# Filler transposes placed in the tensor engine's first-batch schedule, and the PSUM columns they write

A Trainium2 kernel in raw Bass, reviewed for correctness before it was run.

## The reference

~~~python
import numpy as np
import jax
import jax.numpy as jnp
def _softmax(x, axis=-1):
    return jax.nn.softmax(x, axis=axis)
def _gelu(x):
    return jax.nn.gelu(x, approximate=True)
def _silu(x):
    return jax.nn.silu(x)
def _sigmoid(x):
    return jax.nn.sigmoid(x)
def _layernorm(x, axis=-1, eps=1e-05):
    m = jnp.mean(x, axis=axis, keepdims=True)
    v = jnp.var(x, axis=axis, keepdims=True)
    return (x - m) / jnp.sqrt(v + eps)
def _scatter_add(tgt, idx, src, axis=0):
    return tgt.at[idx].add(src)
def _segment_sum(src, seg, n):
    return jax.ops.segment_sum(src, seg, n)
kernel_name = 'mk_prb_d1_jaxref_r8_bd2c1e'
def setup_inputs(seed: int=0):
    np.random.seed(seed)
    _w = jnp.asarray
    def _L0_attn_setup():
        import jax, jax.numpy as jnp
        import numpy as np
        D_MODEL = 128
        N_HEADS = 16
        D_HEAD = 64
        VAR_EPS = 1e-05
        INIT_RANGE = 0.02
        B, S = (2, 256)
        def _layernorm(x, w, b):
            mean = jnp.mean(x, axis=-1, keepdims=True)
            var = jnp.var(x, axis=-1, keepdims=True)
            norm = (x - mean) / jnp.sqrt(var + VAR_EPS)
            return norm * w + b
        key = jax.random.key(seed)
        ks = jax.random.split(key, 6)
        resid_stream = jax.random.normal(ks[0], (B, S, D_MODEL), dtype=jnp.float32)
        attn_mask = jnp.ones((B, S), dtype=jnp.int32)
        W_q = jax.random.normal(ks[1], (N_HEADS, D_MODEL, D_HEAD), dtype=jnp.float32) * INIT_RANGE
        W_k = jax.random.normal(ks[2], (N_HEADS, D_MODEL, D_HEAD), dtype=jnp.float32) * INIT_RANGE
        W_v = jax.random.normal(ks[3], (N_HEADS, D_MODEL, D_HEAD), dtype=jnp.float32) * INIT_RANGE
        W_o = jax.random.normal(ks[4], (N_HEADS, D_HEAD, D_MODEL), dtype=jnp.float32) * INIT_RANGE
        b_q = jnp.zeros((N_HEADS, D_HEAD), dtype=jnp.float32)
        b_k = jnp.zeros((N_HEADS, D_HEAD), dtype=jnp.float32)
        b_v = jnp.zeros((N_HEADS, D_HEAD), dtype=jnp.float32)
        b_o = jnp.zeros((D_MODEL,), dtype=jnp.float32)
        ln_w = jnp.ones((D_MODEL,), dtype=jnp.float32)
        ln_b = jnp.zeros((D_MODEL,), dtype=jnp.float32)
        return dict(resid_stream=resid_stream, attn_mask=attn_mask, W_q=W_q, W_k=W_k, W_v=W_v, W_o=W_o, b_q=b_q, b_k=b_k, b_v=b_v, b_o=b_o, ln_w=ln_w, ln_b=ln_b)
    _L0_attn_in = _L0_attn_setup()
    def _L0_ffn_setup():
        import jax, jax.numpy as jnp
        import numpy as np
        EPS = 1e-05
        def _quantize(W):
            gamma = jnp.mean(jnp.abs(W))
            return jnp.clip(jnp.round(W / (gamma + EPS)), -1.0, 1.0)
        key = jax.random.key(seed)
        k_x, k_w1, k_b1, k_w2, k_b2 = jax.random.split(key, 5)
        n_embd = 128
        d_ff = 4 * n_embd
        B, S = (4, 512)
        bound1 = 1.0 / np.sqrt(n_embd)
        bound2 = 1.0 / np.sqrt(d_ff)
        x = jax.random.normal(k_x, (B, S, n_embd), dtype=jnp.float32)
        W1 = jax.random.uniform(k_w1, (d_ff, n_embd), jnp.float32, -bound1, bound1)
        b1 = jax.random.uniform(k_b1, (d_ff,), jnp.float32, -bound1, bound1)
        W2 = jax.random.uniform(k_w2, (n_embd, d_ff), jnp.float32, -bound2, bound2)
        b2 = jax.random.uniform(k_b2, (n_embd,), jnp.float32, -bound2, bound2)
        return {'x': x, 'W1': W1, 'b1': b1, 'W2': W2, 'b2': b2}
    _L0_ffn_in = _L0_ffn_setup()
    _d = {'L0_attn_resid_stream': _L0_attn_in['resid_stream'], 'L0_attn_attn_mask': _L0_attn_in['attn_mask'], 'L0_attn_W_q': _L0_attn_in['W_q'], 'L0_attn_W_k': _L0_attn_in['W_k'], 'L0_attn_W_v': _L0_attn_in['W_v'], 'L0_attn_W_o': _L0_attn_in['W_o'], 'L0_attn_b_q': _L0_attn_in['b_q'], 'L0_attn_b_k': _L0_attn_in['b_k'], 'L0_attn_b_v': _L0_attn_in['b_v'], 'L0_attn_b_o': _L0_attn_in['b_o'], 'L0_attn_ln_w': _L0_attn_in['ln_w'], 'L0_attn_ln_b': _L0_attn_in['ln_b'], 'L0_ffn_W1': _L0_ffn_in['W1'], 'L0_ffn_b1': _L0_ffn_in['b1'], 'L0_ffn_W2': _L0_ffn_in['W2'], 'L0_ffn_b2': _L0_ffn_in['b2']}
    _x0 = _d['L0_attn_resid_stream']
    _d['L0_attn_resid_stream'] = jax.random.normal(jax.random.fold_in(jax.random.key(seed), 1), (8, 256, 128), dtype=_x0.dtype)
    del _x0
    return _d
def reference(L0_attn_resid_stream, L0_attn_attn_mask, L0_attn_W_q, L0_attn_W_k, L0_attn_W_v, L0_attn_W_o, L0_attn_b_q, L0_attn_b_k, L0_attn_b_v, L0_attn_b_o, L0_attn_ln_w, L0_attn_ln_b, L0_ffn_W1, L0_ffn_b1, L0_ffn_W2, L0_ffn_b2):
    def _L0_attn_ref(resid_stream, attn_mask, W_q, W_k, W_v, W_o, b_q, b_k, b_v, b_o, ln_w, ln_b):
        import jax, jax.numpy as jnp
        import numpy as np
        D_MODEL = 128
        N_HEADS = 16
        D_HEAD = 64
        VAR_EPS = 1e-05
        INIT_RANGE = 0.02
        B, S = (2, 256)
        def _layernorm(x, w, b):
            mean = jnp.mean(x, axis=-1, keepdims=True)
            var = jnp.var(x, axis=-1, keepdims=True)
            norm = (x - mean) / jnp.sqrt(var + VAR_EPS)
            return norm * w + b
        x = _layernorm(resid_stream, ln_w, ln_b)
        q = jnp.einsum('bsd,hde->bshe', x, W_q) + b_q
        k = jnp.einsum('bsd,hde->bshe', x, W_k) + b_k
        v = jnp.einsum('bsd,hde->bshe', x, W_v) + b_v
        scale = D_HEAD ** (-0.5)
        scores = jnp.einsum('bqhe,bkhe->bhqk', q, k) * scale
        sq, sk = (scores.shape[-2], scores.shape[-1])
        causal = jnp.tril(jnp.ones((sq, sk), dtype=bool))
        scores = jnp.where(causal, scores, -jnp.inf)
        pattern = jax.nn.softmax(scores, axis=-1)
        z = jnp.einsum('bhqk,bkhe->bqhe', pattern, v)
        attn_out = jnp.einsum('bqhe,hed->bqd', z, W_o) + b_o
        return attn_out
    def _L0_ffn_ref(x, W1, b1, W2, b2):
        import jax, jax.numpy as jnp
        import numpy as np
        EPS = 1e-05
        def _quantize(W):
            gamma = jnp.mean(jnp.abs(W))
            return jnp.clip(jnp.round(W / (gamma + EPS)), -1.0, 1.0)
        Wq1 = _quantize(W1)
        Wq2 = _quantize(W2)
        h = jax.nn.relu(jnp.einsum('bsd,fd->bsf', x, Wq1) + b1)
        out = jnp.einsum('bsf,df->bsd', h, Wq2) + b2
        return out
    x = L0_attn_resid_stream
    xn = _layernorm(x, axis=-1)
    x = x + _L0_attn_ref(xn, L0_attn_attn_mask, L0_attn_W_q, L0_attn_W_k, L0_attn_W_v, L0_attn_W_o, L0_attn_b_q, L0_attn_b_k, L0_attn_b_v, L0_attn_b_o, L0_attn_ln_w, L0_attn_ln_b) + _L0_ffn_ref(xn, L0_ffn_W1, L0_ffn_b1, L0_ffn_W2, L0_ffn_b2)
    return x
_drawn_inputs = setup_inputs
def setup_inputs(seed=0):
    import zlib
    import numpy as np
    out = dict(_drawn_inputs(seed))
    spreads = {'L0_attn_b_q': (0.0, 0.8),
     'L0_attn_b_k': (0.0, 2.0),
     'L0_attn_b_v': (0.0, 2.0),
     'L0_attn_b_o': (0.0, 2.0),
     'L0_attn_ln_w': (1.0, 0.6),
     'L0_attn_ln_b': (0.0, 0.8)}
    factors = {'L0_attn_W_q': 8.0,
     'L0_attn_W_k': 8.0,
     'L0_attn_W_v': 8.0,
     'L0_attn_W_o': 8.0,
     'L0_ffn_b1': 8.0,
     'L0_ffn_b2': 200.0}
    for name, (base, spread) in spreads.items():
        noise = np.random.default_rng([zlib.crc32(name.encode()), seed]).standard_normal(out[name].shape)
        drawn = base * np.exp(spread * noise) if base else spread * noise
        out[name] = jnp.asarray(drawn.astype(out[name].dtype))
    for name, factor in factors.items():
        out[name] = (out[name] * factor).astype(out[name].dtype)
    return out
~~~

## The kernel before

This version passed the check below.

Parts that the change does not touch are left out, as marked.

~~~python
import numpy as np
import concourse.bass as bass
from concourse import mybir
from contextlib import ExitStack
F32 = mybir.dt.float32
F32R = mybir.dt.float32r
ACT = mybir.ActivationFunctionType
ALU = mybir.AluOpType
P = 128
B, S, D = 8, 256, 128
H, E = 16, 64
FF = 512
EPS = 1e-5
PAIRS = H // 2
TILES = S // P
NT = B * TILES
FC = FF // P
SCALE = E ** -0.5
MASKED = -3.0e38
HALF = [slice(0, H * E // 2), slice(H * E // 2, H * E)]
PARTS = [("q", slice(0, 2 * P)), ("k", slice(0, 2 * P)), ("q", slice(2 * P, 4 * P)), ("k", slice(2 * P, 4 * P)),
         ("v", HALF[0]), ("q", HALF[1]), ("k", HALF[1]), ("v", HALF[1])]
NBUF = 8
DUOS = PAIRS // 2
QB = 32
QT = P // QB
BUSY = (12, 5)
PE_HEAD = ("xa:0 xb:1 pr0:1 pr1:2 pr2:3 pr3:1 xn:0 s0 s1 pr4:3 v0:0 pr5:2 v1:1 ta:0 pr6:3 s2 s3 f0:3 s4 s5 pr7:1 "
           "v2:3 v3:3 xh+:0 f1:2 s6 s7 z0:0 pr0+:1 pr1+:2 pr2+:3 pr3+:1 xn+:0 s0+")
PE_PLAN = ("z1-:2 s1 pr4:3 v0:0 pr5:2 v1:1 pr6:3 s2 s3 oa-:2 f0:3 z2-:1 z3-:0 s4 s5 pr7:1 v2:3 ob- v3:3 xh+:0 "
           "f1:2 s6 s7 z0:0 pr0+:1 pr1+:2 pr2+:3 pr3+:1 xn+:0 s0+")
PE_TAIL = ("s1 z1-:3 pr4:1 s2 pr5:2 s3 pr6:0 s4 v0:3 pr7:1 s5 z2-:0 s6 z3-:2 s7 oa-:1 v1:0 f0:2 ob- v2:3 f1:1 "
           "v3:0 z0:2 z1:3 z2:2 z3:1 oa:3 ob")
ACT_HEAD = ("wh0 wh1 wh2 xa wh3 wh4 pr0 pr1 xn pr2 e0 e1 pr3 aa wh5 oh pr4 e2 e3 pr5 pr6 e4 e5 e6 e7 f0 e8")
ACT_PLAN = ("pr7- e9- e10- e11- xh f1- e12- e13- z0- pr0 e14- pr1 e15- xn pr2 e0 z1- e1 pr3 pr4 e2 e3 pr5 pr6 e4 "
            "e5 e6 e7 z2- z3- f0 e8")
ACT_TAIL = ("pr7- e9- e10- e11- xh f1- e12- e13- z0- pr0 pr1 e14- e15- pr2 xn e0 pr3 e1 e2 z1- e3 pr4 e4 e5 e6 e7 "
            "pr5 e8 pr6 e9 pr7 e10 e11 z2- e12 e13 e14 e15 z3- f0 z0 f1 z1 z2 z3")
DVE_HEAD = ("lz nh wl0 wl1 wl2 xb wl3 xl m0 m1 xn m2 m3 v0 ln+ i0 th te0 te1 i1 m4 v1 m5 t0 i2 m6 m7 t1 t2 m8 m9 "
            "m10 i3 v2 m11 i4 t3 xh+ m12 m13 v3 m14 i5 i6 m15 z0 t4 t5 m0+ i7 t6")
DVE_PLAN = ("m1 xn z1- m2 t7- m3 v0 ln+ i0 i1 m4 v1 m5 t0 i2 m6 m7 t1 t2 z2- m8 z3- m9 m10 i3 v2 m11 o- i4 t3 xh+ "
            "m12 m13 v3 m14 i5 i6 m15 z0 t4 t5 m0+ i7 t6")
DVE_TAIL = ("m1 m2 m3 t7- i0 xn m4 m5 z1- m6 i1 m7 i2 t0 m8 i3 t1 m9 m10 t2 m11 i4 t3 m12 i5 m13 t4 m14 m15 i6 t5 "
            "z2- i7 z3- t6 v0 t7 o- v1 v2 v3 z0 z1 z2 z3 o")
POOL_HEAD = ("bo hs np vl0 g0 g1 vl1 ol p0 p1 p2 ln+ p3 xl+ p4 p5 p6 p7 h0 h1")
POOL_PLAN = ("p0 p1 p2 ln+ p3 xl+ p4 p5 p6 p7 h0 h1")
POOL_TAIL = ("p0 p1 p2 p3 p4 p5 p6 p7 h0 h1")
SP_HEAD = ("d0")
SP_PLAN = ("d1- d2- d3- d0 st-")
SP_TAIL = ("d1- d2- d3- d0 d1 d2 d3 st- st")
def steps(plan, batch):
    out = []
    for word in plan.split():
        name, _, bank = word.partition(":")
        off = {"-": -1, "+": 1}.get(name[-1], 0)
        name = name.rstrip("+-")
        kind = name.rstrip("0123456789")
        out.append((kind, int(name[len(kind):] or 0), batch + off, int(bank) if bank else None))
    return out
def whole(head, plan, tail):
    out = steps(head, 0)
    for batch in range(1, B - 1):
        out += steps(plan, batch)
    return out + steps(tail, B - 1)
PE_STEPS, ACT_STEPS, DVE_STEPS, POOL_STEPS, SP_STEPS = (
    whole(*plans) for plans in ((PE_HEAD, PE_PLAN, PE_TAIL), (ACT_HEAD, ACT_PLAN, ACT_TAIL),
                                (DVE_HEAD, DVE_PLAN, DVE_TAIL), (POOL_HEAD, POOL_PLAN, POOL_TAIL),
                                (SP_HEAD, SP_PLAN, SP_TAIL)))
BANK = {(kind, index, b): at for kind, index, b, at in PE_STEPS if at is not None}
def before_it():
    standing, out = {}, {}
    for kind, index, b, at in PE_STEPS:
        if at is not None:
            out[kind, index, b] = standing.get(at)
            standing[at] = (kind, index, b)
    return out
BEFORE = before_it()
def attention_ffn_kernel(nc, x, xT, w_q, w_k, w_v, w_o, w1T_in, w2T_in, columns, b_v, outT):
    ctx = ExitStack()
    with ctx:
        def sb(name, shape, dt=F32):
            return ctx.enter_context(nc.sbuf_tensor(name, shape, dt))
        def sem(name):
            return ctx.enter_context(nc.semaphore(name))
        ident = sb("ident", [P, P])
        ones = sb("ones", [P, P])
        causal = sb("causal", [P, S])
        causal_first = sb("causal_first", [P, P])
        wq_raw = sb("wq_raw", [P, H * E])
        wk_raw = sb("wk_raw", [P, H * E])
        wv_raw = sb("wv_raw", [P, H * E])
        raw = {"q": wq_raw, "k": wk_raw, "v": wv_raw}
        whi = {n: sb(f"w{n}_hi", [P, H * E], F32R) for n in "qkv"}
        wlo = {n: sb(f"w{n}_lo", [P, H * E], F32R) for n in "qkv"}
        wo = sb("wo", [P, PAIRS, D])
        wo_hi = sb("wo_hi", [P, PAIRS, D], F32R)
        wo_lo = sb("wo_lo", [P, PAIRS, D], F32R)
        w1T_raw = sb("w1T_raw", [D, FF])
        w2T_raw = sb("w2T_raw", [P, FC * D])
        w1T = sb("w1T", [D, FC, P], F32R)
        w2T = sb("w2T", [P, FC, D], F32R)
        abs_sum = sb("abs_sum", [P, 2])
        thr = sb("thr", [P, 2])
        nthr = sb("nthr", [P, 2])
        NVEC = 2 * PAIRS + FC + 4
        vecs = sb("vecs", [P, NVEC])
        BQ, BK, B1, LW, LB, BO, B2 = 0, PAIRS, 2 * PAIRS, *range(2 * PAIRS + FC, NVEC)
        bv_all = sb("bv_all", [P, H * E])
        out_bias = sb("out_bias", [D, 1])
        x_all = sb("x_all", [P, NT, D])
        stats = sb("stats", [P, TILES, 6])
        mv = sb("mv", [P, TILES, 2])
        spread = sb("spread", [P, 2 * TILES])
        rstd = sb("rstd", [P, 2 * TILES])
        power = sb("power", [P, 2 * TILES])
        xn_cur = sb("xn_cur", [P, TILES, D])
        xh_cur = sb("xh_cur", [P, TILES, D])
        xnT_hi = sb("xnT_hi", [D, S], F32R)
        xnT_lo = sb("xnT_lo", [D, S], F32R)
        x2T = sb("x2T", [D, S])
        x2T_hi = sb("x2T_hi", [D, S], F32R)
        x2T_lo = sb("x2T_lo", [D, S], F32R)
        qk = sb("qk", [P, NBUF, 2, S])
        v = sb("v", [P, TILES, H * E])
        hT = sb("hT", [P, FC, S])
        hT_hi = sb("hT_hi", [P, FC, S], F32R)
        hT_lo = sb("hT_lo", [P, FC, S], F32R)
        zT_hi = sb("zT_hi", [P, PAIRS, S], F32R)
        zT_lo = sb("zT_lo", [P, PAIRS, S], F32R)
        xT_cur = sb("xT_cur", [D, 2, S])
        out_sb = sb("out_sb", [D, 2, S])
        scratch = out_sb[:, :, :].rearrange("d n s -> d (n s)")
        W = S + P
        prob = sb("prob", [P, NBUF, 2, QT, 3, QB])
        blocks = sb("blocks", [P, DUOS, QT * 3, 2, 2, QB])
        pT = sb("pT", [P, DUOS, QT, 3, 2, 2, QB])
        neg_max = sb("neg_max", [P, NBUF, 4])
        slot_mark = sb("slot_mark", [P, NBUF])
        row_sum = sb("row_sum", [P, NBUF, 4])
        inv_sum = sb("inv_sum", [P, NBUF, 4])
        s_ps = ctx.enter_context(nc.psum_tensor("s_ps", [P, 2, 2, 512], F32))
        m_ps = ctx.enter_context(nc.psum_tensor("m_ps", [P, 4, 512], F32))
        x_in = [sem(f"x_in{n}") for n in range(3)]
        w_in = [sem(f"w_in{n}") for n in range(8)]
        xT_in = [sem(f"xT_in{n}") for n in range(2)]
        wo_in = sem("wo_in")
        w12_in = sem("w12_in")
        vec_in = sem("vec_in")
        bias_in = sem("bias_in")
        pT_in = [sem(f"pT_in{n}") for n in range(DUOS)]
        out_done = [sem(f"out_done{n}") for n in range(2)]
        xh_first_psd = sem("xh_first_in_psum")
        abs_total = sem("abs_total")
        pr_psd, v_psd, s_psd, z_psd, f_psd = (sem(f"{n}_in_psum") for n in ("pr", "v", "s", "z", "f"))
        o_psd, xh_psd, xn_psd = (sem(f"{n}_in_psum") for n in ("o", "xh", "xn"))
        w_hi_done = sem("w_hi_done")
        wo_hi_done = sem("wo_hi_done")
        act_chain = sem("act_chain")
        abs_ready = sem("abs_ready")
        qk_ready = sem("qk_ready")
        exp_done = sem("exp_done")
        z_hi = sem("z_hi")
        f_done = sem("f_done")
        xh_first_hi = sem("xh_first_hi")
        xh_hi = sem("xh_hi")
        xn_hi = sem("xn_hi")
        dve_chain = sem("dve_chain")
        w_lo_done = sem("w_lo_done")
        thr_ready = sem("thr_ready")
        tern_ready = sem("tern_ready")
        stats_done = sem("stats_done")
        mv_ready = sem("mv_ready")
        first_spread = sem("first_spread")
        xh_first = sem("xh_first")
# ... lines 175 to 251 left out
        def _(pool):
            nc.gpsimd.memset(ident[:, :], 0.0).then_inc(pool_chain, 1)
            nc.gpsimd.memset(ones[:, :], 1.0).then_inc(consts, 1)
            pool.wait_ge(pool_chain, 1)
            nc.gpsimd.affine_select(out=ident[:, :], in_=ident[:, :], compare_op=ALU.not_equal, fill=1.0,
                                    base=0, pattern=[[-1, P]], channel_multiplier=1).then_inc(consts, 1)
            nc.gpsimd.memset(power[:, :], -0.5).then_inc(pool_chain, 1)
# ... lines 259 to 361 left out
        def _(act):
# ... lines 363 to 376 left out
            def exponentials(b, pair, h):
                wait(act, max_ready, 2 * PAIRS * b + 2 * pair + h + 1)
                j = pair % NBUF
                nc.scalar.activation(prob[:, j, h, :, 1:3, :].rearrange("p j g k -> p g j k"),
                                     s_ps[:, pair % 2, h, 0:S].rearrange("p (g j k) -> p g j k", g=2, j=QT), ACT.Exp,
                                     bias=neg_max[:, j, h:h + 1], scale=-1.0, accum_out=row_sum[:, j, h:h + 1])
                nc.scalar.activation(prob[:, j, h, :, 0, :], s_ps[:, pair % 2, h, S:W].rearrange("p (j k) -> p j k", j=QT),
                                     ACT.Exp, bias=neg_max[:, j, 2 + h:3 + h], scale=-1.0,
                                     accum_out=row_sum[:, j, 2 + h:3 + h]).then_inc(exp_done, 1)
# ... lines 386 to 395 left out
            def first_heads_input():
                act.wait_ge(vec_in, 16)
                act.wait_ge(xh_first_psd, 1)
                nc.scalar.activation(x2T_hi[:, :], bank("xa", 0, 0)[:, 0:S], ACT.Identity, bias=vecs[:, LB:LB + 1],
                                     scale=vecs[:, LW:LW + 1]).then_inc(xh_first_hi, 1)
            def heads_input(b):
                wait(act, xh_psd, b)
                nc.scalar.activation(x2T_hi[:, :], bank("xh", 0, b)[:, 0:S], ACT.Identity, bias=vecs[:, LB:LB + 1],
                                     scale=vecs[:, LW:LW + 1]).then_inc(xh_hi, 1)
            def hidden_input(b):
                wait(act, xn_psd, b + 1)
                nc.scalar.activation(xnT_hi[:, :], bank("xn", 0, b)[:, 0:S], ACT.Copy).then_inc(xn_hi, 1)
            def prepare_ffn():
                act.wait_ge(w12_in, 32)
# ... lines 410 to 414 left out
            for kind, index, b, _ in ACT_STEPS:
# ... lines 416 to 421 left out
                elif kind == "f":
                    hidden(b, index)
                elif kind == "xh":
                    heads_input(b)
                elif kind == "xn":
                    hidden_input(b)
                elif kind == "xa":
                    first_heads_input()
                elif kind == "wh":
# ... lines 431 to 437 left out
        def _(dve):
            def low_part(n):
                name, cols = PARTS[n]
                dve.wait_ge(w_hi_done, n + 1)
                nc.vector.tensor_tensor(wlo[name][:, cols], raw[name][:, cols], whi[name][:, cols].bitcast(F32),
                                        ALU.subtract).then_inc(w_lo_done, 1)
            def thresholds():
                dve.wait_ge(abs_total, 1)
                nc.vector.tensor_scalar(thr[:, :], bank("ta", 0, 0)[:, 0:2], 0.5 / (FF * D), 0.5 * EPS, ALU.mult, ALU.add)\
                    .then_inc(thr_ready, 1)
                dve.wait_ge(thr_ready, 1)
                nc.vector.tensor_scalar(nthr[:, :], thr[:, :], -1.0, None, ALU.mult).then_inc(dve_chain, 1)
            def ternary(n):
                w = (w1T_raw, w2T_raw)[n][:, :]
                dst = (w1T[:, :, :].rearrange("d c p -> d (c p)"), w2T[:, :, :].rearrange("p c d -> p (c d)"))[n]
                dve.wait_ge(w12_in, 32)
                if n:
                    dve.wait_ge(tern_ready, 1)
                else:
                    dve.wait_ge(dve_chain, 1)
                nc.vector.tensor_scalar(scratch[:, :], w, nthr[:, n:n + 1], None, ALU.is_lt).then_inc(dve_chain, 1)
                dve.wait_ge(dve_chain, n + 2)
                nc.vector.scalar_tensor_tensor(out=dst, in0=w, scalar=thr[:, n:n + 1], in1=scratch[:, :],
                                               op0=ALU.is_gt, op1=ALU.subtract).then_inc(tern_ready, 1)
            def statistics(b):
                if b < len(x_in):
                    dve.wait_ge(x_in[b], 16)
                for t in range(TILES):
                    last = nc.vector.bn_stats(stats[:, t, :], x_all[:, b * TILES + t:b * TILES + t + 1, :]
                                              .rearrange("p a d -> p (a d)"))
                last.then_inc(stats_done, 1)
            def aggregate(b):
                wait(dve, stats_done, b + 1)
                for t in range(TILES):
                    last = nc.vector.bn_aggr(mv[:, t, :], stats[:, t, :])
                last.then_inc(mv_ready, 1)
            def maxima(b, pair, h):
                j = pair % NBUF
                if (b, pair, h) == (0, 0, 0):
                    dve.wait_ge(masks, 4)
                if h == 0:
                    wait(dve, s_psd, PAIRS * b + pair + 1)
                    nc.vector.tensor_copy(slot_mark[:, j:j + 1], causal[:, 0:1])
                for col, cols, mask in ((h, slice(0, S), causal[:, :]), (2 + h, slice(S, W), causal_first[:, :])):
                    sc = s_ps[:, pair % 2, h, cols]
                    last = nc.vector.tensor_tensor_reduce(out=sc, in0=sc, in1=mask, scale=-SCALE, scalar=-MASKED,
                                                          op0=ALU.add, op1=ALU.min, accum_out=neg_max[:, j, col:col + 1])
                last.then_inc(max_ready, 1)
            def inverse(b, pair):
                wait(dve, exp_done, 2 * PAIRS * b + 2 * pair + 2)
                j = pair % NBUF
                nc.vector.reciprocal(inv_sum[:, j, :], row_sum[:, j, :]).then_inc(inv_ready, 1)
            def turn_blocks(b, pair):
                wait(dve, prob_ready, PAIRS * b + pair + 1)
                duo, n = divmod(pair, 2)
                wait(dve, pT_in[duo], 16 * QT * b)
                nc.vector.transpose(blocks[:, duo, :, n, :, :], prob[:, pair % NBUF, :, :, :, :]
                                    .rearrange("p h j g k -> p (j g) h k")).then_inc(turned, 1)
            def low_heads(b, duo):
                wait(dve, z_hi, PAIRS // 2 * b + duo + 1)
                both = slice(2 * duo, 2 * duo + 2)
                nc.vector.tensor_tensor(zT_lo[:, both, :], halves("z", duo, b), zT_hi[:, both, :].bitcast(F32),
                                        ALU.subtract).then_inc(z_lo, 1)
            def values(b, n):
                half, t = divmod(n, TILES)
                if (b, n) == (0, 0):
                    dve.wait_ge(bias_in, 16)
                wait(dve, v_psd, 4 * b + n + 1)
                nc.vector.tensor_tensor(v[:, t, HALF[half]], bank("v", n, b), bv_all[:, HALF[half]], ALU.add).then_inc(v_done, 1)
            def output(b):
                if b == 0:
                    dve.wait_ge(out_bias_ready, 1)
                wait(dve, o_psd, b + 1)
                dve.wait_ge(xT_in[b % 2], 16 * (b // 2 + 1))
                wait(dve, out_done[b % 2], 16 * (b // 2))
                nc.vector.scalar_tensor_tensor(out=out_sb[:, b % 2, :], in0=bank("oa", 0, b)[:, 0:S],
                                               scalar=out_bias[:, :], in1=xT_cur[:, b % 2, :], op0=ALU.add, op1=ALU.add)\
                    .then_inc(o_done, 1)
            def first_heads_spread():
                wait(dve, mv_ready, 1)
                nc.vector.tensor_scalar(spread[:, TILES:2 * TILES], mv[:, :, 1], 1.0 + EPS, EPS * EPS, ALU.mult, ALU.add)\
                    .then_inc(first_spread, 1)
            def first_heads_norm():
                dve.wait_ge(rstd_first, 1)
                for t in range(TILES):
                    nc.vector.tensor_scalar(xh_cur[:, t:t + 1, :], x_all[:, t:t + 1, :], mv[:, t, 0:1],
                                            rstd[:, TILES + t:TILES + t + 1], ALU.subtract, ALU.mult).then_inc(xh_first, 1)
            def first_heads_input():
                dve.wait_ge(vec_in, 16)
                dve.wait_ge(xh_first_psd, 2)
                nc.vector.tensor_scalar(x2T[:, :], bank("xb", 0, 0)[:, 0:S], vecs[:, LW:LW + 1], vecs[:, LB:LB + 1],
                                        ALU.mult, ALU.add).then_inc(x2_raw_first, 1)
            def heads_input(b):
                wait(dve, xh_hi, b)
                nc.vector.tensor_scalar(x2T[:, :], bank("xh", 0, b)[:, 0:S], vecs[:, LW:LW + 1], vecs[:, LB:LB + 1],
                                        ALU.mult, ALU.add).then_inc(x2_raw, 1)
            def first_low_input():
                wait(dve, x2_raw_first, 1)
                wait(dve, xh_first_hi, 1)
                nc.vector.tensor_tensor(x2T_lo[:, :], x2T[:, :], x2T_hi[:, :].bitcast(F32), ALU.subtract)\
                    .then_inc(x2_lo_first, 1)
            def hidden_input(b):
                wait(dve, xn_hi, b + 1)
                nc.vector.tensor_tensor(xnT_lo[:, :], bank("xn", 0, b)[:, 0:S], xnT_hi[:, :].bitcast(F32), ALU.subtract)\
                    .then_inc(xn_lo, 1)
            for kind, index, b, _ in DVE_STEPS:
                if kind == "m":
                    maxima(b, index // 2, index % 2)
                elif kind == "i":
                    inverse(b, index)
                elif kind == "t":
                    turn_blocks(b, index)
                elif kind == "z":
                    low_heads(b, index)
                elif kind == "v":
                    values(b, index)
                elif kind == "ln":
                    statistics(b)
                    aggregate(b)
                elif kind == "o":
                    output(b)
                elif kind == "xh":
                    heads_input(b)
                elif kind == "xn":
                    hidden_input(b)
                elif kind == "lz":
                    statistics(b)
                    aggregate(b)
                    first_heads_spread()
                elif kind == "xb":
                    first_heads_input()
                elif kind == "nh":
                    first_heads_norm()
                elif kind == "xl":
                    first_low_input()
                elif kind == "wl":
                    low_part(index)
                elif kind == "th":
                    thresholds()
                else:
                    ternary(index)
        @block.tensor
        def _(pe):
            pe.wait_ge(consts, 2)
            def stay_busy(n):
                for _ in range(n):
                    nc.tensor.transpose(s_ps[:, 1, 1, 0:P], ident[:, :], ident[:, :])
            stay_busy(BUSY[0])
            def wait_taken(step):
                if BEFORE[step] is None:
                    return
                kind, index, b = BEFORE[step]
                if kind == "pr":
                    wait(pe, qk_ready, PAIRS * b + index + 1)
                elif kind == "v":
                    wait(pe, v_done, 4 * b + index + 1)
                elif kind == "z":
                    wait(pe, z_lo, PAIRS // 2 * b + index + 1)
                elif kind == "f":
                    wait(pe, f_done, 2 * b + index + 1)
                elif kind == "oa":
                    wait(pe, o_done, b + 1)
                elif kind == "xa":
                    wait(pe, xh_first_hi, 1)
                elif kind == "xb":
                    wait(pe, x2_raw_first, 1)
                elif kind == "xh":
                    wait(pe, x2_raw, b)
                elif kind == "xn":
                    wait(pe, xn_lo, b + 1)
                else:
                    pe.wait_ge(thr_ready, 1)
            def wait_low_input(b):
                if b == 0:
                    pe.wait_ge(x2_lo_first, 1)
                else:
                    wait(pe, x2_lo, b)
            def project(b, pair):
                if pair == 0:
                    wait_low_input(b)
                if b == 0 and pair >= PAIRS // 2:
                    pe.wait_ge(late_lo, 2)
                elif b == 0 and pair > 0:
                    pe.wait_ge(w_lo_done, 2 + 2 * (pair // 2))
                cols = slice(pair * P, pair * P + P)
                for n, kind in enumerate("qk"):
                    dst = halves("pr", pair, b)[:, n, :]
                    if b == 0 and pair == 0:
                        pe.wait_ge(w_lo_done, n + 1)
                    nc.tensor.matmul(dst, wlo[kind][:, cols], x2T_hi[:, :], start=True, stop=False)
                    nc.tensor.matmul(dst, whi[kind][:, cols], x2T_hi[:, :], start=False, stop=False)
                    last = nc.tensor.matmul(dst, whi[kind][:, cols], x2T_lo[:, :], start=False, stop=True)
                last.then_inc(pr_psd, 1)
            def values(b, n):
                half, t = divmod(n, TILES)
                if n == 0:
                    wait_low_input(b)
                if b == 0:
                    pe.wait_ge(wv_lo_done, half + 1)
                toks, dst = slice(t * P, t * P + P), bank("v", n, b)
                nc.tensor.matmul(dst, x2T_lo[:, toks], whi["v"][:, HALF[half]], start=True, stop=False)
                nc.tensor.matmul(dst, x2T_hi[:, toks], wlo["v"][:, HALF[half]], start=False, stop=False)
                nc.tensor.matmul(dst, x2T_hi[:, toks], whi["v"][:, HALF[half]], start=False, stop=True).then_inc(v_psd, 1)
            def scores(b, pair):
                wait(pe, qk_ready, PAIRS * b + pair + 1)
                wait(pe, exp_done, 2 * PAIRS * b + 2 * (pair - 2) + 2)
                j, half, first_use = pair % NBUF, QB // 2, b == 0 and pair < 2
                def product(places, side, keys, at, h):
                    rows = slice(h * E, h * E + E)
                    return nc.tensor.matmul(at[side * E:side * E + E], qk[rows, j, 0, places], keys[rows], start=True, stop=True)
                k_tiles = qk[:, j, 1, :].rearrange("e (g j k) -> e g j k", g=TILES, j=QT)
                into = [s_ps[:, pair % 2, h, 0:W].rearrange("p (g j k) -> p g j k", g=3, j=QT) for h in range(2)]
                for h in range(2):
                    product(slice(2 * E, 3 * E), 0, k_tiles[:, 0:2, :, :], into[h][:, 0:2, :, :], h)
                for h in range(2):
                    product(slice(3 * E, 4 * E), 1, k_tiles[:, 0, :, :], into[h][:, 0, :, :], h)
                seen = slice(0, QB) if first_use else slice(half, QB)
                for h in range(2):
                    product(slice(3 * E, 4 * E), 1, k_tiles[:, 1, :, seen], into[h][:, 1, :, seen], h)
                for h in range(2):
                    product(slice(E, 2 * E), 1, k_tiles[:, 0, :, :], into[h][:, 2, :, :], h)
                seen = slice(0, QB) if first_use else slice(0, half)
                for h in range(2):
                    last = product(slice(0, E), 0, k_tiles[:, 0, :, seen], into[h][:, 2, :, seen], h)
                last.then_inc(s_psd, 1)
            def heads(b, duo):
                if duo % 2 == 0:
                    wait(pe, v_done, 4 * b + duo + 2)
                pe.wait_ge(pT_in[duo], 16 * QT * (b + 1))
                dst = halves("z", duo, b)
                for n in range(2):
                    pair = 2 * duo + n
                    for h in range(2):
                        cols = slice((2 * pair + h) * E, (2 * pair + h) * E + E)
                        nc.tensor.matmul(dst[h * E:h * E + E, n, :], v[:, 0, cols],
                                         pT[:, duo, :, 0:2, n, h, :].rearrange("p i g q -> p g i q"), start=True, stop=False)
                    for h in range(2):
                        cols = slice((2 * pair + h) * E, (2 * pair + h) * E + E)
                        last = nc.tensor.matmul(dst[h * E:h * E + E, n, P:S], v[:, 1, cols], pT[:, duo, :, 2, n, h, :],
                                                start=False, stop=True)
                last.then_inc(z_psd, 1)
            def hidden(b, n):
                if b == 0:
                    pe.wait_ge(tern_ready, 1)
                if n == 0:
                    wait(pe, xn_lo, b + 1)
                for half in range(2):
                    c, dst = 2 * n + half, halves("f", n, b)[:, half, :]
                    nc.tensor.matmul(dst, w1T[:, c, :], xnT_lo[:, :], start=True, stop=False)
                    last = nc.tensor.matmul(dst, w1T[:, c, :], xnT_hi[:, :], start=False, stop=True)
                last.then_inc(f_psd, 1)
            def first_output(b):
                dst = bank("oa", 0, b)[:, 0:S]
                if b == 0:
                    pe.wait_ge(tern_ready, 2)
                    pe.wait_ge(wo_lo_done, 1)
                wait(pe, h_ready, 2 * b + 2)
                for hid in (hT_hi, hT_lo):
                    for c in range(FC):
                        nc.tensor.matmul(dst, w2T[:, c, :], hid[:, c, :], start=(hid is hT_hi and c == 0), stop=False)
                wait(pe, z_lo, PAIRS // 2 * b + 2)
                for p in range(PAIRS // 2):
                    nc.tensor.matmul(dst, wo_lo[:, p, :], zT_hi[:, p, :], start=False, stop=False)
                    nc.tensor.matmul(dst, wo_hi[:, p, :], zT_lo[:, p, :], start=False, stop=False)
                    nc.tensor.matmul(dst, wo_hi[:, p, :], zT_hi[:, p, :], start=False, stop=False)
            def last_output(b):
                dst = bank("oa", 0, b)[:, 0:S]
                for p in range(PAIRS // 2, PAIRS):
                    if p % 2 == 0:
                        wait(pe, z_lo, PAIRS // 2 * b + p // 2 + 1)
                    nc.tensor.matmul(dst, wo_lo[:, p, :], zT_hi[:, p, :], start=False, stop=False)
                    nc.tensor.matmul(dst, wo_hi[:, p, :], zT_lo[:, p, :], start=False, stop=False)
                    last = nc.tensor.matmul(dst, wo_hi[:, p, :], zT_hi[:, p, :], start=False, stop=(p == PAIRS - 1))
                last.then_inc(o_psd, 1)
            def turn_first_heads_input(kind):
                for t in range(TILES):
                    pe.wait_ge(xh_first, t + 1)
                    last = nc.tensor.transpose(bank(kind, 0, 0)[:, t * P:t * P + P], xh_cur[:, t, :], ident[:, :])
                last.then_inc(xh_first_psd, 1)
            def turn_heads_input(b):
                wait(pe, norm_ready, b + 1)
                for t in range(TILES):
                    last = nc.tensor.transpose(bank("xh", 0, b)[:, t * P:t * P + P], xh_cur[:, t, :], ident[:, :])
                last.then_inc(xh_psd, 1)
            def turn_hidden_input(b):
                wait(pe, norm_ready, b + 1)
                for t in range(TILES):
                    last = nc.tensor.transpose(bank("xn", 0, b)[:, t * P:t * P + P], xn_cur[:, t, :], ident[:, :])
                last.then_inc(xn_psd, 1)
            def total_ffn():
                pe.wait_ge(abs_ready, 1)
                nc.tensor.matmul(bank("ta", 0, 0)[:, 0:2], ones[:, :], abs_sum[:, :], start=True, stop=True).then_inc(abs_total, 1)
            for kind, index, b, at in PE_STEPS:
                if at is not None:
                    wait_taken((kind, index, b))
                if kind == "pr":
                    project(b, index)
                elif kind == "v":
                    values(b, index)
                elif kind == "s":
                    scores(b, index)
                elif kind == "z":
                    heads(b, index)
                elif kind == "f":
                    hidden(b, index)
                elif kind == "oa":
                    first_output(b)
                elif kind == "ob":
                    last_output(b)
                elif kind == "xh":
                    turn_heads_input(b)
                elif kind in ("xa", "xb"):
                    turn_first_heads_input(kind)
                    if kind == "xb":
                        stay_busy(BUSY[1])
                elif kind == "xn":
                    turn_hidden_input(b)
                else:
                    total_ffn()
_INS = ["L0_attn_resid_stream", "L0_attn_attn_mask", "L0_attn_W_q", "L0_attn_W_k", "L0_attn_W_v", "L0_attn_W_o",
        "L0_attn_b_q", "L0_attn_b_k", "L0_attn_b_v", "L0_attn_b_o", "L0_attn_ln_w", "L0_attn_ln_b",
        "L0_ffn_W1", "L0_ffn_b1", "L0_ffn_W2", "L0_ffn_b2"]
def laid_out(x, _, w_q, w_k, w_v, w_o, b_q, b_k, b_v, b_o, ln_w, ln_b, w1, b1, w2, b2):
    def by_place(a):
        return np.concatenate([a[:, :P], a[:, S - E:], a[:, P:S - E]], axis=1)
    def by_input(w):
        return w.transpose(1, 0, 2).reshape(D, H * E)
    columns = np.stack([*b_q.reshape(PAIRS, P), *b_k.reshape(PAIRS, P), *b1.reshape(FC, P), ln_w, ln_b, b_o, b2], axis=1)
    x = by_place(x)
    return {"x": x, "xT": x.transpose(0, 2, 1), "w_q": by_input(w_q), "w_k": by_input(w_k), "w_v": by_input(w_v),
            "w_o": w_o.reshape(PAIRS, P, D).transpose(1, 0, 2).reshape(P, PAIRS * D), "w1T": w1.T,
            "w2T": w2.T.reshape(FC, P, D).transpose(1, 0, 2).reshape(P, FC * D), "columns": columns,
            "b_v": b_v.reshape(1, H * E)}
def kernel(**inputs):
    import concourse.bacc as bacc
    from concourse.bass_utils import run_bass_kernel_spmd
    nc = bacc.Bacc("TRN2", target_bir_lowering=False, num_devices=1)
    arrays, args = {}, []
    for name, a in laid_out(*(np.asarray(inputs[name]) for name in _INS)).items():
        a = np.ascontiguousarray(a)
        arrays[f"in_{name}"] = a
        args.append(nc.dram_tensor(f"in_{name}", a.shape, mybir.dt.from_np(a.dtype), kind="ExternalInput").ap())
    args.append(nc.dram_tensor("outT", (B, D, S), F32, kind="ExternalOutput").ap())
    attention_ffn_kernel(nc, *args)
    r = run_bass_kernel_spmd(nc, [arrays], core_ids=[0])
    out = r.results[0]["outT"].transpose(0, 2, 1)
    return np.concatenate([out[:, :P], out[:, S - E:], out[:, P:S - E]], axis=1)
~~~

## The change

The first batch leaves the tensor engine idle while it waits for the other engines, and its clock falls back during those gaps. The change adds a schedule word `wk<n>` that runs `n` dummy identity transposes in four of the gaps. The dummy output moves from columns 0:128 to columns 384:512 of `s_ps[:, 1, 1]`, which the scores (columns 0:384) never use, so the fillers can run while scores are live. No semaphore, operand or result changes.

~~~diff
--- before.py
+++ after.py
@@ -24,10 +24,10 @@
 DUOS = PAIRS // 2
 QB = 32
 QT = P // QB
 BUSY = (12, 5)
-PE_HEAD = ("xa:0 xb:1 pr0:1 pr1:2 pr2:3 pr3:1 xn:0 s0 s1 pr4:3 v0:0 pr5:2 v1:1 ta:0 pr6:3 s2 s3 f0:3 s4 s5 pr7:1 "
-           "v2:3 v3:3 xh+:0 f1:2 s6 s7 z0:0 pr0+:1 pr1+:2 pr2+:3 pr3+:1 xn+:0 s0+")
+PE_HEAD = ("xa:0 xb:1 pr0:1 pr1:2 pr2:3 pr3:1 xn:0 s0 s1 pr4:3 v0:0 pr5:2 v1:1 ta:0 wk14 pr6:3 s2 s3 f0:3 wk26 s4 wk10 s5 "
+           "wk4 pr7:1 v2:3 v3:3 xh+:0 f1:2 s6 s7 z0:0 pr0+:1 pr1+:2 pr2+:3 pr3+:1 xn+:0 s0+")
 PE_PLAN = ("z1-:2 s1 pr4:3 v0:0 pr5:2 v1:1 pr6:3 s2 s3 oa-:2 f0:3 z2-:1 z3-:0 s4 s5 pr7:1 v2:3 ob- v3:3 xh+:0 "
            "f1:2 s6 s7 z0:0 pr0+:1 pr1+:2 pr2+:3 pr3+:1 xn+:0 s0+")
 PE_TAIL = ("s1 z1-:3 pr4:1 s2 pr5:2 s3 pr6:0 s4 v0:3 pr7:1 s5 z2-:0 s6 z3-:2 s7 oa-:1 v1:0 f0:2 ob- v2:3 f1:1 "
            "v3:0 z0:2 z1:3 z2:2 z3:1 oa:3 ob")
@@ -580,9 +580,9 @@
         def _(pe):
             pe.wait_ge(consts, 2)
             def stay_busy(n):
                 for _ in range(n):
-                    nc.tensor.transpose(s_ps[:, 1, 1, 0:P], ident[:, :], ident[:, :])
+                    nc.tensor.transpose(s_ps[:, 1, 1, 384:512], ident[:, :], ident[:, :])
             stay_busy(BUSY[0])
             def wait_taken(step):
                 if BEFORE[step] is None:
                     return
@@ -751,8 +751,10 @@
                     if kind == "xb":
                         stay_busy(BUSY[1])
                 elif kind == "xn":
                     turn_hidden_input(b)
+                elif kind == "wk":
+                    stay_busy(index)
                 else:
                     total_ffn()
 _INS = ["L0_attn_resid_stream", "L0_attn_attn_mask", "L0_attn_W_q", "L0_attn_W_k", "L0_attn_W_v", "L0_attn_W_o",
         "L0_attn_b_q", "L0_attn_b_k", "L0_attn_b_v", "L0_attn_b_o", "L0_attn_ln_w", "L0_attn_ln_b",
~~~

## The check

The check is the build for the chip, then a run in the instruction-level simulator with its race detector on. The run must end, and the outputs must be finite and agree with the reference within bounds. The ways it can end:

A. it passes
B. a data race: two accesses to the same memory (SBUF, PSUM or DRAM) that nothing orders, a PSUM bank conflict among them
C. a semaphore race: a wait that different increments can meet, or an increment or clear that is not ordered with a wait and can change what the wait sees
D. deadlock or hang: instructions wait on each other for ever, whether the build finds the cycle, the simulator stops, or the run times out
E. NaN or inf turns up in an output or on the way
F. wrong values: finite, but they differ from the reference by more than the check allows
G. a read of memory that was never written or still holds another tile's data, or an access out of bounds
H. the build refuses the kernel: no space, an operand or instruction that the hardware rules do not allow, or a check of the builder such as low-precision accumulation
I. the chip stops the program with an error

## The review, before the run

**Schedule parsing.** `steps` turns `wk14` into kind "wk", index 14, bank None. `BANK` and `BEFORE` skip it, so every `wait_taken` stays as it was. The new `elif kind == "wk"` catches it before `total_ffn`. No semaphore is incremented or waited on by a filler, so no count changes and no new wait can deadlock. Safe.

**Values.** Nothing reads columns 384:512, because scores stop at `W = 384`. Every score product is `start=True, stop=True`, so no accumulation group is open in that bank when a transpose touches its written-bits.

**Uninitialised reads.** The old dummy wrote columns 0:128, so a score read might have leaned on it. With `first_use`, pair 1 writes groups 0, 1 and 2 in full on both 64-row sides, so it did not. Safe.

**Bounds.** 384:512 ends exactly at the bank's 512 fp32 columns. The output is fp32, 128 by 128. Safe.

**PSUM bank ownership.** `s_ps` is `[P, 2, 2, 512]` fp32, so each `[i, h]` is one whole 2 KiB bank. The fillers write all 128 partitions of bank (1,1). That bank also holds the h = 1 scores of every odd pair, which DVE rewrites in `maxima` and ACT reads in `exponentials`. The Trainium skill's PSUM page says two engines on one bank and quadrant collide even at disjoint columns. Moving the columns therefore removes the overlap of bytes but not the bank conflict.

The older code respects this rule. The first heads input is transposed into two banks, `xa` and `xb`, so ACT and DVE can read at once. The later `heads_input` on DVE waits for `xh_hi` although it reads nothing that ACT wrote.

The order around each filler:

- `wk14` follows `ta:0`. `BEFORE` of `ta` is `v0`, so PE has waited for `v_done >= 1`. DVE runs `v0` after `m3`, so `m2 m3` are finished. On ACT, PE knows only `qk_ready >= 4`, `abs_ready` and the weight splits. ACT's order is `aa wh5 oh pr4 e2 e3`, and `e3` reads `s_ps[:, 1, 1, 0:S]`. PE first waits for `exp_done >= 4` in `s3`, after `wk14`. `e3` does not wait for `wk14` either. Unordered.
- `wk26` follows `s3` and `f0`. `s3` put pair 3's scores into bank (1,1). PE has `exp_done >= 4`, `qk_ready >= 7` and `tern_ready >= 1`. `m7`, which rewrites the bank, needs only `s_psd >= 4`; `e7` then reads it. Neither is ordered against the 26 transposes.
- `wk10` follows `s4`, which waited for `exp_done >= 6`, that is `e5`. `m7` and `e7` are the next work on this bank, and `s5` waits for `exp_done >= 8`. The filler occupies the gap in which `e7` must run, so overlap in time is likely as well as permitted.
- `wk4` follows `s5` with `exp_done >= 8`. DVE runs `v2` before `m11`, and PE produces `v2` after `wk4`, so `m11` and `e11` are ordered behind it. Safe.

The start-up fillers (`BUSY`) run before `s1` on the same engine, with no reader of that bank yet. Safe.

**Least trust.** `s_ps[:, 1, 1, 384:512]` as target for `wk14`, `wk26` and `wk10`. A detector that works by bank reports PE against ACT (`e3` or `e7`) or against DVE (`m7`). The version passes only if the detector compares bytes alone. A bank no other engine is using, or waits on `exp_done` before each filler, would close it.

**Numerics.** Unchanged.

A 11%, B 83%, C 1%, D 1%, E 1%, F 1%, G 1%, H 0.5%, I 0.5%.

Forecast: B

## The result

The version failed with a data race.

~~~text
PsumBankConflict: PSUM bank conflict (core 0): PE WRITE(s_ps) and the earlier Activation READ(s_ps) both use PSUM bank 3, partitions 0-31, and nothing orders them: the earlier instruction is Activation instruction #30 and engine PE is only synchronized with Activation instructions through #22. Two engines may not access one 2048-byte PSUM bank within the same 32-partition quadrant at the same time, reads included and whether or not their bytes overlap (here partitions 0-127 on Activation and 0-127 on PE): the bank is one single-ported RAM per partition and the hardware does not arbitrate. On trn2 the NEFF runs to completion and NRT reports TRAINIUM_NC_ERROR_TYPE_PSUM_COLLISION (NRT_EXEC_COMPLETED_WITH_ERR, code 1004), a colliding read can return corrupted data and a colliding Activation or DVE write is mostly dropped; measured for every pairing of a PE write, an Activation read or write and a DVE read or write in one block, clean across quadrants and across banks. Order the two with a semaphore wait, or put them on different banks. (neuron-cc's scheduler fences such pairs, in a pass concourse does not run; Tile serializes the accesses to each PSUM bank.)
Prior Instruction I-865 : ACT Activation out=[dt.float32@prob_set+1152:[[6144, 128], [96, 4], [1, 32]], dt.float32@row_sum_set+7:[[32, 128], [1, 1]]] in=[dt.float32@s_ps_set+1792:[[2048, 128], [1, 128]], dt.float32@neg_max_set+7:[[32, 128], [1, 1]], -1, 0] func=ActivationFunctionType.Exp  update:S[exp_done]++1
Current Instruction I-2636 :  PE Matmult out=[dt.float32@s_ps_set+1920:[[2048, 128], [1, 128]]] in=[dt.float32@ident_set:[[128, 128], [1, 128]], dt.float32@ident_set:[[128, 128], [1, 128]]] start_tensor_calc=True stop_tensor_calc=True is_transpose=True tile_size=(128, 128) tile_position=(0, 0) 
~~~

## The repair

A later version passed the same check. Against the failing version:

~~~diff
--- before.py
+++ after.py
@@ -19,20 +19,20 @@
 MASKED = -3.0e38
 HALF = [slice(0, H * E // 2), slice(H * E // 2, H * E)]
 PARTS = [("q", slice(0, 2 * P)), ("k", slice(0, 2 * P)), ("q", slice(2 * P, 4 * P)), ("k", slice(2 * P, 4 * P)),
          ("v", HALF[0]), ("q", HALF[1]), ("k", HALF[1]), ("v", HALF[1])]
 NBUF = 8
 DUOS = PAIRS // 2
 QB = 32
 QT = P // QB
 BUSY = (12, 5)
-PE_HEAD = ("xa:0 xb:1 pr0:1 pr1:2 pr2:3 pr3:1 xn:0 s0 s1 pr4:3 v0:0 pr5:2 v1:1 ta:0 wk14 pr6:3 s2 s3 f0:3 wk26 s4 wk10 s5 "
-           "wk4 pr7:1 v2:3 v3:3 xh+:0 f1:2 s6 s7 z0:0 pr0+:1 pr1+:2 pr2+:3 pr3+:1 xn+:0 s0+")
+PE_HEAD = ("xa:0 xb:1 pr0:1 pr1:2 pr2:3 pr3:1 xn:0 s0 s1 pr4:3 v0:0 pr5:2 v1:1 ta:0 wk14 pr6:3 s2 s3 f0:3 wk26:0 s4 wk10:0 s5 "
+           "pr7:1 v2:3 v3:3 xh+:0 f1:2 s6 s7 z0:0 pr0+:1 pr1+:2 pr2+:3 pr3+:1 xn+:0 s0+")
 PE_PLAN = ("z1-:2 s1 pr4:3 v0:0 pr5:2 v1:1 pr6:3 s2 s3 oa-:2 f0:3 z2-:1 z3-:0 s4 s5 pr7:1 v2:3 ob- v3:3 xh+:0 "
            "f1:2 s6 s7 z0:0 pr0+:1 pr1+:2 pr2+:3 pr3+:1 xn+:0 s0+")
 PE_TAIL = ("s1 z1-:3 pr4:1 s2 pr5:2 s3 pr6:0 s4 v0:3 pr7:1 s5 z2-:0 s6 z3-:2 s7 oa-:1 v1:0 f0:2 ob- v2:3 f1:1 "
            "v3:0 z0:2 z1:3 z2:2 z3:1 oa:3 ob")
 ACT_HEAD = ("wh0 wh1 wh2 xa wh3 wh4 pr0 pr1 xn pr2 e0 e1 pr3 aa wh5 oh pr4 e2 e3 pr5 pr6 e4 e5 e6 e7 f0 e8")
 ACT_PLAN = ("pr7- e9- e10- e11- xh f1- e12- e13- z0- pr0 e14- pr1 e15- xn pr2 e0 z1- e1 pr3 pr4 e2 e3 pr5 pr6 e4 "
             "e5 e6 e7 z2- z3- f0 e8")
 ACT_TAIL = ("pr7- e9- e10- e11- xh f1- e12- e13- z0- pr0 pr1 e14- e15- pr2 xn e0 pr3 e1 e2 z1- e3 pr4 e4 e5 e6 e7 "
             "pr5 e8 pr6 e9 pr7 e10 e11 z2- e12 e13 e14 e15 z3- f0 z0 f1 z1 z2 z3")
@@ -573,22 +573,22 @@
                 elif kind == "wl":
                     low_part(index)
                 elif kind == "th":
                     thresholds()
                 else:
                     ternary(index)
         @block.tensor
         def _(pe):
             pe.wait_ge(consts, 2)
-            def stay_busy(n):
+            def stay_busy(n, into):
                 for _ in range(n):
-                    nc.tensor.transpose(s_ps[:, 1, 1, 384:512], ident[:, :], ident[:, :])
-            stay_busy(BUSY[0])
+                    nc.tensor.transpose(into, ident[:, :], ident[:, :])
+            stay_busy(BUSY[0], s_ps[:, 1, 1, 0:P])
             def wait_taken(step):
                 if BEFORE[step] is None:
                     return
                 kind, index, b = BEFORE[step]
                 if kind == "pr":
                     wait(pe, qk_ready, PAIRS * b + index + 1)
                 elif kind == "v":
                     wait(pe, v_done, 4 * b + index + 1)
                 elif kind == "z":
@@ -599,19 +599,19 @@
                     wait(pe, o_done, b + 1)
                 elif kind == "xa":
                     wait(pe, xh_first_hi, 1)
                 elif kind == "xb":
                     wait(pe, x2_raw_first, 1)
                 elif kind == "xh":
                     wait(pe, x2_raw, b)
                 elif kind == "xn":
                     wait(pe, xn_lo, b + 1)
-                else:
+                elif kind == "ta":
                     pe.wait_ge(thr_ready, 1)
             def wait_low_input(b):
                 if b == 0:
                     pe.wait_ge(x2_lo_first, 1)
                 else:
                     wait(pe, x2_lo, b)
             def project(b, pair):
                 if pair == 0:
                     wait_low_input(b)
@@ -743,23 +743,25 @@
                 elif kind == "oa":
                     first_output(b)
                 elif kind == "ob":
                     last_output(b)
                 elif kind == "xh":
                     turn_heads_input(b)
                 elif kind in ("xa", "xb"):
                     turn_first_heads_input(kind)
                     if kind == "xb":
-                        stay_busy(BUSY[1])
+                        stay_busy(BUSY[1], s_ps[:, 1, 1, 0:P])
                 elif kind == "xn":
                     turn_hidden_input(b)
                 elif kind == "wk":
-                    stay_busy(index)
+                    if at is None:
+                        wait(pe, exp_done, 2)
+                    stay_busy(index, s_ps[:, 0, 1, 0:P] if at is None else bank(kind, index, b)[:, 0:P])
                 else:
                     total_ffn()
 _INS = ["L0_attn_resid_stream", "L0_attn_attn_mask", "L0_attn_W_q", "L0_attn_W_k", "L0_attn_W_v", "L0_attn_W_o",
         "L0_attn_b_q", "L0_attn_b_k", "L0_attn_b_v", "L0_attn_b_o", "L0_attn_ln_w", "L0_attn_ln_b",
         "L0_ffn_W1", "L0_ffn_b1", "L0_ffn_W2", "L0_ffn_b2"]
 def laid_out(x, _, w_q, w_k, w_v, w_o, b_q, b_k, b_v, b_o, ln_w, ln_b, w1, b1, w2, b2):
     def by_place(a):
         return np.concatenate([a[:, :P], a[:, S - E:], a[:, P:S - E]], axis=1)
     def by_input(w):
~~~

## Which parts matter

Each of these was run through the same check:

- only the part of the repair at lines 28 to 29 (from `PE_HEAD = ("xa:0 xb:1 pr0:1 pr1:2 pr2:3 pr3:1 xn:0 s0 s1 pr4:3 v0:0 pr`) of the failing version: failed with a data race, as before
- only the part of the repair at lines 608 to 608 (from `else:`) of the failing version: failed with a data race, as before
- the repair without its part at lines 28 to 29 (from `PE_HEAD = ("xa:0 xb:1 pr0:1 pr1:2 pr2:3 pr3:1 xn:0 s0 s1 pr4:3 v0:0 pr`) of the failing version: failed with a data race ("PsumBankConflict: PSUM bank conflict (core 0): PE WRITE(s_ps) and the earlier DVE WRITE(s_ps) both use PSUM bank 1, partitions 0-31, and nothing orders them: the earlier instruction is DVE instruction #54 and engine PE is only synchronized with DVE instructions through #42. Two engines may not access one 2048-byte PSUM bank within the same 32-partition quadrant at the same time, reads included and whether or not their bytes overlap (here partitions 0-127 on DVE and 0-127 on PE): the bank is one single-ported RAM per partition and the hardware does not ar")
- the repair without its part at lines 608 to 608 (from `else:`) of the failing version: passed the check

## Why

**The fault.** Two lines together cause it. `PE_HEAD` puts `wk14` after `ta:0`, and `stay_busy` writes `s_ps[:, 1, 1, 384:512]`.

Each `s_ps[:, i, h]` is 512 fp32, one whole bank, so `[1, 1]` is the bank at element 1536 of a partition. Columns 384:512 are free of data, but the bank is not free of users: it also holds the head-1 scores of odd pairs.

**Reading the message.**
- The transpose writes `s_ps_set+1920`, which is 1536 + 384.
- The Activation read starts at `s_ps_set+1792`, which is 1536 + 256, and takes 128 columns. That is the `S:W` slice, the second activation in `exponentials`.
- Its output is `prob_set+1152`. One slot of `prob` is 2·4·3·32 = 768 and one head is 384, so 1152 is slot 1, head 1.
- Slot 1, head 1 is step `e3`. The fillers after start-up are only in the first batch.

**Which filler.** `e3` reads what `s1` wrote, so the start-up fillers, which precede `s1` on PE, are ordered before it. `s3` waits for `exp_done >= 2*(3-2)+2 = 4`, which is `e3` itself, so fillers after `s3` are ordered behind it. Only `wk14` lies between.

Besides the weight splits, PE's waits before `wk14` that lead to ACT reach `qk_ready >= 4` (`v1:1`, standing after `pr3`) and `abs_ready >= 1` (`total_ffn`). In `ACT_HEAD` the order is `pr3 aa wh5 oh pr4 e2 e3`, so `e3` is later than anything PE has seen. That agrees with "only synchronized with Activation instructions through #22" against #30. The bytes are disjoint (256:384 and 384:512); the bank and partitions are the same.

By the code, `wk26` and `wk10` were also unordered against `m7` and `e7` in this bank. The message does not report them, and no run isolates them.

**The repair.** It is a cure; three of the fillers stay.
- `wk14` moves to `s_ps[:, 0, 1, 0:P]` behind `wait(pe, exp_done, 2)`. Pair 0's exponentials are then done, and the next writer of that bank, `s2`, follows on PE and rewrites columns 0:128 in full.
- `wk26:0` and `wk10:0` go through `bank(kind, index, b)`. In bank 0 of the plan `wk26` follows `ta`, whose reader is covered by `thr_ready`, and `wk10` follows `wk26` on PE; the next user is `xh+:0`, on PE.
- `wk4` is dropped. In its old place it was ordered by the code: `m11` follows `v2` on DVE, and PE produces `v2` after `wk4`. Without a bank number it would now land in pair 4's bank, unordered against `m9`.

**What the runs decide.** The `PE_HEAD` lines alone still fail: by the code the old `stay_busy` still writes every filler, `wk14` among them, to `s_ps[:, 1, 1, 384:512]`. The repair without them fails too, now PE against a DVE write in bank 1. So those lines and some of the `stay_busy` changes are needed together. The change from `else:` to `elif kind == "ta":` is not needed: without it the check passes. It only avoids repeating the `thr_ready` wait after a filler.

Returning the two `BUSY` calls to columns `0:P` has nothing to do with the fault by the code; not run alone.

**Not settled.** Which filler met the DVE write in the bank 1 failure is not shown. By the code `wk26` against `m5`, `wk10` against `m9` and `wk4` against `m9` were all unordered there. Whether `wait(pe, exp_done, 2)` is needed is also open: `e0 e1` precede `pr3` on ACT, and PE has already waited for `pr3`.

## On a chip

It can do harm on a chip. The Trainium skill's PSUM page measured a TensorE write against a ScalarE read in one bank and quadrant raising `PSUM_COLLISION` (status 1004) even at disjoint columns, with wrong data returned to the reader; here that would be `e3`'s scores. Whether `wk14` and `e3` overlap in time on hardware is not shown.

## The review in hindsight

The forecast was right, and the first unordered pair it listed is the one the tool reported. The deciding step was treating `[1, 1]` as one whole bank and then asking what PE had waited for before `wk14`. "PE first waits for `exp_done >= 4` in `s3`, after `wk14`" is exactly the gap in the message. It also refused the argument that moving the columns makes the filler safe: "removes the overlap of bytes but not the bank conflict".

One detail was incomplete. It said `e3` "reads `s_ps[:, 1, 1, 0:S]`", but `exponentials` issues two activations on that bank, and the reported one is the second, over `S:W`. The conclusion is unaffected, since both lie in the same bank.

Its clearing of `wk4` holds by the code; the repair dropped that filler, and no run tests it alone in its old place. Its closing suggestion, a bank no other engine is using or waits on `exp_done`, is the shape the repair took.

## What to carry to other kernels

When dummy or warm-up matmuls are added to a schedule, treat each output as a write to the whole 2 KiB bank on every quadrant it touches; unused columns of a live bank are no refuge. For each insertion point, list the last semaphore value the tensor engine has waited for and compare it with every other engine's reads and writes of that bank. Give the filler a bank that is idle there, or a wait on that bank's last user; then check that the bank's next user is ordered behind the filler, that no live data lies in the columns it writes, and that no accumulation group is open in that bank. Moving fillers to another bank needs the same check again: the partial repair simply met a DVE write in bank 1.
